# A change to a kernel

A Trainium2 kernel in raw Bass. Each change is traced through the code before it is run; then its result is given, and at the end why.

## The reference

~~~python
import numpy as np
import jax
import jax.numpy as jnp
def _softmax(x, axis=-1):
    return jax.nn.softmax(x, axis=axis)
def _gelu(x):
    return jax.nn.gelu(x, approximate=True)
def _silu(x):
    return jax.nn.silu(x)
def _sigmoid(x):
    return jax.nn.sigmoid(x)
def _layernorm(x, axis=-1, eps=1e-05):
    m = jnp.mean(x, axis=axis, keepdims=True)
    v = jnp.var(x, axis=axis, keepdims=True)
    return (x - m) / jnp.sqrt(v + eps)
def _scatter_add(tgt, idx, src, axis=0):
    return tgt.at[idx].add(src)
def _segment_sum(src, seg, n):
    return jax.ops.segment_sum(src, seg, n)
kernel_name = 'mk_flamingo_gated_d1_seqx_r2_655dac'
def setup_inputs(seed: int=0):
    np.random.seed(seed)
    _w = jnp.asarray
    def _rec_inputs():
        import jax
        import jax.numpy as jnp
        _rk = jax.random.key(seed)
        x = -0.0003929 + 0.9999 * jax.random.normal(jax.random.fold_in(_rk, 1), (4, 2048, 512), jnp.float32)
        _lenS = 2048 - jax.random.randint(jax.random.fold_in(_rk, 7), (4,), 0, max(1, 2048 // 4) + 1, jnp.int32)
        _lenS2 = 77 - jax.random.randint(jax.random.fold_in(_rk, 8), (4,), 0, max(1, 77 // 4) + 1, jnp.int32)
        _ctx_768P = jax.random.normal(jax.random.fold_in(_rk, 11), (4, 16, 384), jnp.float32)
        _ctx_768c = jax.random.dirichlet(jax.random.fold_in(_rk, 511), 0.3 * jnp.ones((16,), jnp.float32), (4, 77))
        _ctx_768t = jnp.einsum('bsk,bkd->bsd', _ctx_768c, _ctx_768P)
        _ctx_768t = _ctx_768t * jax.lax.rsqrt(jnp.mean(jnp.square(_ctx_768t)) + 1e-12) * 0.953939
        ctx_768 = 2.09791e-05 + 1.00001 * (_ctx_768t + 0.3 * jax.random.normal(jax.random.fold_in(_rk, 611), (4, 77, 384), jnp.float32))
        _g = jax.random.normal(jax.random.fold_in(_rk, 9001), (2, 1), jnp.float32)
        _g = jnp.sign(_g) * jnp.maximum(jnp.abs(_g), 1.0) + (_g == 0) * 1.0
        g_xattn = _g[0]
        g_ffn = _g[1]
        return (x, ctx_768, g_xattn, g_ffn)
    x, ctx_768, g_xattn, g_ffn = _rec_inputs()
    def _L0_xattn_setup():
        import jax, jax.numpy as jnp
        import numpy as np
        HEADS = 8
        DIM_HEAD = 64
        QUERY_DIM = 512
        CONTEXT_DIM = 384
        INNER = HEADS * DIM_HEAD
        key = jax.random.key(seed)
        ks = jax.random.split(key, 7)
        B, Sq, Skv = (4, 2048, 512)
        x = jax.random.normal(ks[0], (B, Sq, QUERY_DIM), dtype=jnp.float32)
        context = jax.random.normal(ks[1], (B, Skv, CONTEXT_DIM), dtype=jnp.float32)
        Wq = jax.random.normal(ks[2], (QUERY_DIM, INNER), dtype=jnp.float32) * QUERY_DIM ** (-0.5)
        Wk = jax.random.normal(ks[3], (CONTEXT_DIM, INNER), dtype=jnp.float32) * CONTEXT_DIM ** (-0.5)
        Wv = jax.random.normal(ks[4], (CONTEXT_DIM, INNER), dtype=jnp.float32) * CONTEXT_DIM ** (-0.5)
        Wo = jax.random.normal(ks[5], (INNER, QUERY_DIM), dtype=jnp.float32) * INNER ** (-0.5)
        bo = jax.random.normal(ks[6], (QUERY_DIM,), dtype=jnp.float32) * 0.01
        return {'x': x, 'context': context, 'Wq': Wq, 'Wk': Wk, 'Wv': Wv, 'Wo': Wo, 'bo': bo}
    _L0_xattn_all = _L0_xattn_setup()
    _L0_xattn_in = {k: v for k, v in _L0_xattn_all.items() if k in ('Wq', 'Wk', 'Wv', 'Wo', 'bo')}
    del _L0_xattn_all
    def _L0_ffn_setup():
        import jax, jax.numpy as jnp
        import numpy as np
        EPS = 1e-05
        def act_quant(x):
            scale = 127.0 / jnp.clip(jnp.max(jnp.abs(x), axis=-1, keepdims=True), EPS, None)
            q = jnp.clip(jnp.round(x * scale), -128.0, 127.0) / scale
            return x + jax.lax.stop_gradient(q - x)
        def weight_quant(w):
            scale = 1.0 / jnp.clip(jnp.mean(jnp.abs(w)), EPS, None)
            q = jnp.clip(jnp.round(w * scale), -1.0, 1.0) / scale
            return w + jax.lax.stop_gradient(q - w)
        def bitlinear(x, w):
            return act_quant(x) @ weight_quant(w).T
        key = jax.random.key(seed)
        k1, k2, k3, k4 = jax.random.split(key, 4)
        H, I = (512, 2048)
        B, S = (4, 2048)
        init = 0.02
        x = jax.random.normal(k1, (B, S, H), dtype=jnp.float32)
        w_gate = jax.random.normal(k2, (I, H), dtype=jnp.float32) * init
        w_up = jax.random.normal(k3, (I, H), dtype=jnp.float32) * init
        w_down = jax.random.normal(k4, (H, I), dtype=jnp.float32) * init
        return {'x': x, 'w_gate': w_gate, 'w_up': w_up, 'w_down': w_down}
    _L0_ffn_all = _L0_ffn_setup()
    _L0_ffn_in = {k: v for k, v in _L0_ffn_all.items() if k in ('w_gate', 'w_up', 'w_down')}
    del _L0_ffn_all
    return {'x': x, 'ctx_768': ctx_768, 'g_xattn': g_xattn, 'g_ffn': g_ffn, 'L0_xattn_Wq': _L0_xattn_in['Wq'], 'L0_xattn_Wk': _L0_xattn_in['Wk'], 'L0_xattn_Wv': _L0_xattn_in['Wv'], 'L0_xattn_Wo': _L0_xattn_in['Wo'], 'L0_xattn_bo': _L0_xattn_in['bo'], 'L0_ffn_w_gate': _L0_ffn_in['w_gate'], 'L0_ffn_w_up': _L0_ffn_in['w_up'], 'L0_ffn_w_down': _L0_ffn_in['w_down']}
def reference(x, ctx_768, g_xattn, g_ffn, L0_xattn_Wq, L0_xattn_Wk, L0_xattn_Wv, L0_xattn_Wo, L0_xattn_bo, L0_ffn_w_gate, L0_ffn_w_up, L0_ffn_w_down):
    import jax
    import jax.numpy as jnp
    def _L0_xattn_ref(x, context, Wq, Wk, Wv, Wo, bo):
        import jax, jax.numpy as jnp
        import numpy as np
        HEADS = 8
        DIM_HEAD = 64
        QUERY_DIM = 512
        CONTEXT_DIM = 384
        INNER = HEADS * DIM_HEAD
        B, Sq, _ = x.shape
        h, d = (HEADS, DIM_HEAD)
        scale = d ** (-0.5)
        q = (x @ Wq).reshape(B, Sq, h, d).transpose(0, 2, 1, 3)
        k = (context @ Wk).reshape(B, -1, h, d).transpose(0, 2, 1, 3)
        v = (context @ Wv).reshape(B, -1, h, d).transpose(0, 2, 1, 3)
        scores = jnp.einsum('bhid,bhjd->bhij', q, k) * scale
        attn = jax.nn.softmax(scores, axis=-1)
        out = jnp.einsum('bhij,bhjd->bhid', attn, v)
        out = out.transpose(0, 2, 1, 3).reshape(B, Sq, h * d)
        return out @ Wo + bo
    def _L0_ffn_ref(x, w_gate, w_up, w_down):
        import jax, jax.numpy as jnp
        import numpy as np
        EPS = 1e-05
        def act_quant(x):
            scale = 127.0 / jnp.clip(jnp.max(jnp.abs(x), axis=-1, keepdims=True), EPS, None)
            q = jnp.clip(jnp.round(x * scale), -128.0, 127.0) / scale
            return x + jax.lax.stop_gradient(q - x)
        def weight_quant(w):
            scale = 1.0 / jnp.clip(jnp.mean(jnp.abs(w)), EPS, None)
            q = jnp.clip(jnp.round(w * scale), -1.0, 1.0) / scale
            return w + jax.lax.stop_gradient(q - w)
        def bitlinear(x, w):
            return act_quant(x) @ weight_quant(w).T
        g = bitlinear(x, w_gate)
        u = bitlinear(x, w_up)
        h = jnp.square(jax.nn.relu(g)) * u
        return bitlinear(h, w_down)
    x = x + jnp.tanh(g_xattn[0]) * _L0_xattn_ref(_layernorm(x, axis=-1), ctx_768, L0_xattn_Wq, L0_xattn_Wk, L0_xattn_Wv, L0_xattn_Wo, L0_xattn_bo)
    x = x + jnp.tanh(g_ffn[0]) * _L0_ffn_ref(_layernorm(x, axis=-1), L0_ffn_w_gate, L0_ffn_w_up, L0_ffn_w_down)
    return x
_drawn_inputs = setup_inputs
def setup_inputs(seed=0):
    import zlib
    import numpy as np
    out = dict(_drawn_inputs(seed))
    spreads = {}
    factors = {'L0_xattn_bo': 7.812}
    for name, (base, spread) in spreads.items():
        noise = np.random.default_rng([zlib.crc32(name.encode()), seed]).standard_normal(out[name].shape)
        drawn = base * np.exp(spread * noise) if base else spread * noise
        out[name] = jnp.asarray(drawn.astype(out[name].dtype))
    for name, factor in factors.items():
        out[name] = (out[name] * factor).astype(out[name].dtype)
    return out
~~~

## The kernel

This version passes the check below. Parts that the changes do not touch are left out, as marked.

~~~python
from contextlib import ExitStack
import concourse.bass as bass
from concourse import mybir
ALU = mybir.AluOpType
ACT = mybir.ActivationFunctionType
AX = mybir.AxisListType.X
F32 = mybir.dt.float32
F32R = mybir.dt.float32r
BF16 = mybir.dt.bfloat16
I16 = mybir.dt.int16
P = 128
BATCH, SEQ, DIM = 4, 2048, 512
KEYS, CTX = 77, 384
HEADS, HEAD = 8, 64
INNER = HEADS * HEAD
FFN = 2048
TILES = BATCH * SEQ // P
TILES_PER_BATCH = SEQ // P
QUAD = 4
QUADS = TILES // QUAD
BATCH_QUADS = TILES_PER_BATCH // QUAD
DC = DIM // P
CC = CTX // P
HP = HEADS // 2
PAIR_KEYS = 2 * KEYS
ALL_KEYS = HEADS * KEYS
HALF_KEYS = ALL_KEYS // 2
KC = -(-ALL_KEYS // P)
LAST_ROWS = ALL_KEYS - (KC - 1) * P
PROBS = KC * P
FC = FFN // P
HALF = FFN // 2
WEIGHT = DC * FFN
PIECES = 4
PIECE = WEIGHT // PIECES
# ... lines 36 to 53 left out
def gated_block(nc, x_tok, x_feat, ctx_t, wk, wv, wq_t, wo, bo, gates, wg_t, wu_t, wd_t, out, a_scr, v_scr):
    with ExitStack() as keep:
        def sb(name, shape, dt):
            return keep.enter_context(nc.sbuf_tensor(name, shape, dt))
        kept = Kept()
        kept.ident_f = sb("ident_f", [P, P], F32)
        kept.ident_b = sb("ident_b", [P, P], BF16)
        kept.neg_half = sb("neg_half", [P, 1], F32)
        kept.w_gate = sb("w_gate", [P, DC, FFN], BF16)
        kept.w_up = sb("w_up", [P, DC, FFN], BF16)
        kept.w_down = sb("w_down", [P, FC, DIM], BF16)
        kept.hidden_unit = sb("hidden_unit", [P, 1], F32)
        kept.down_unit = sb("down_unit", [P, 1], F32)
        kept.down_inv = sb("down_inv", [P, 1], F32)
        kept.a_raw = sb("a_raw", [P, DC, ALL_KEYS], F32)
        kept.v_raw = sb("v_raw", [P, KC, DIM], F32)
        kept.xf_sb = sb("xf_sb", [P, 2, DC, P], F32)
        kept.staged = sb("staged", [P, WEIGHT], F32)
        with nc.sbuf_tensor("staged_up", [P, WEIGHT], F32) as kept.staged_up:
            pass
# ... lines 74 to 83 stand in the diff
        kept.xf_high_done = keep.enter_context(nc.semaphore("xf_high_done"))
        kept.xf_low_done = keep.enter_context(nc.semaphore("xf_low_done"))
        kept.scores_done = keep.enter_context(nc.semaphore("scores_done"))
        prepare(nc, x_tok, x_feat, ctx_t, wk, wv, wq_t, wo, bo, gates, wg_t, wu_t, wd_t, a_scr, v_scr, kept)
        run_tiles(nc, x_tok, x_feat, out, a_scr, v_scr, kept)
def prepare(nc, x_tok, x_feat, ctx_t, wk, wv, wq_t, wo, bo, gates, wg_t, wu_t, wd_t, a_scr, v_scr, kept):
    ident_f, ident_b, neg_half, w_gate, w_up = kept.ident_f, kept.ident_b, kept.neg_half, kept.w_gate, kept.w_up
    hidden_unit, down_unit, down_inv, staged, staged_up = kept.hidden_unit, kept.down_unit, kept.down_inv, kept.staged, kept.staged_up
    a_raw, v_raw, a_sb, x_sb, xf_sb, xf_high, xf_low = (kept.a_raw, kept.v_raw, kept.a_sb, kept.x_sb, kept.xf_sb,
                                                        kept.xf_high, kept.xf_low)
    s_ps, x_loaded, xf_loaded = kept.s_ps, kept.x_loaded, kept.xf_loaded
    a_high_done, a_split_done, scores_done = kept.a_high_done, kept.a_split_done, kept.scores_done
    xf_high_done, xf_low_done = kept.xf_high_done, kept.xf_low_done
    with ExitStack() as ctx:
        def sb(name, shape, dt):
            return ctx.enter_context(nc.sbuf_tensor(name, shape, dt))
        def sem(name):
            return ctx.enter_context(nc.semaphore(name))
# ... lines 102 to 129 left out
        v_ps = ctx.enter_context(nc.psum_tensor("v_ps", [P, 4, 512], F32))
        value_banks = [v_ps[:, q, 0:BATCH * KEYS] for q in range(HP)]
        misc_ps = v_ps[:, 3, :]
        V_RING = 3
# ... lines 134 to 458 left out
def run_tiles(nc, x_tok, x_feat, out, a_scr, v_scr, kept):
    ident_f, ident_b, neg_half = kept.ident_f, kept.ident_b, kept.neg_half
    w_gate, w_up, w_down, staged = kept.w_gate, kept.w_up, kept.w_down, kept.staged
    hidden_unit, down_unit, down_inv = kept.hidden_unit, kept.down_unit, kept.down_inv
    a_raw, v_raw, a_sb, x_sb, xf_sb, xf_high, xf_low = (kept.a_raw, kept.v_raw, kept.a_sb, kept.x_sb, kept.xf_sb,
                                                        kept.xf_high, kept.xf_low)
    s_ps, x_loaded, xf_loaded = kept.s_ps, kept.x_loaded, kept.xf_loaded
    a_high_done, a_split_done, scores_done = kept.a_high_done, kept.a_split_done, kept.scores_done
    xf_high_done, xf_low_done = kept.xf_high_done, kept.xf_low_done
    x_tok = x_tok.rearrange("(k o) p d -> k o p d", o=QUAD)
    x_feat = x_feat.rearrange("(k o) p c t -> k o p c t", o=QUAD)
    out = out.rearrange("(k o) p d -> k o p d", o=QUAD)
    with ExitStack() as ctx:
        def sb(name, shape, dt):
            return ctx.enter_context(nc.sbuf_tensor(name, shape, dt))
        def sem(name):
            return ctx.enter_context(nc.semaphore(name))
        v_sb = sb("v_sb", [P, 2, KC, DIM], F32R)
        probs = sb("probs", [P, PROBS], F32)
# ... lines 478 to 483 stand in the diff
        stats1 = sb("stats1", [P, 6], F32)
        mean_var1 = sb("mean_var1", [P, 2], F32)
        var_eps1 = sb("var_eps1", [P, 1], F32)
        rstd1 = sb("rstd1", [P, 1], F32)
# ... lines 488 to 514 left out
        h_marked = staged[:, 3 * FFN:4 * FFN]
        gu_ps = ctx.enter_context(nc.psum_tensor("gu_ps", [P, 2, 2, 512], F32))
# ... lines 517 to 537 stand in the diff
        centred_done, x_max_done, x_top_done = sem("centred_done"), sem("x_max_done"), sem("x_top_done")
        x_inv_done, x_scale_done, x_marked_done = sem("x_inv_done"), sem("x_scale_done"), sem("x_marked_done")
# ... lines 540 to 543 left out
        relu_done = [sem(f"relu_done{n}") for n in range(2)]
# ... lines 545 to 557 left out
        ones_placed = sem("ones_placed")
        class Step:
# ... lines 560 to 568 left out
            def before(self, d):
                return self.count(d)
            def through(self, d):
                return self.count(d + 1)
            def par(self, d):
                return (self.o + d) % 2
            def ring(self, d):
                return (self.o + d) % QUAD
            def quad(self, d):
                return self.k + (self.o + d) // QUAD
            def loads(self, d):
                return 16 * (QUAD // 2) * self.k + 16 * ((self.o + d) // 2 + 1)
            def turns_before(self, d):
# ... lines 582 to 587 stand in the diff
                return self.fixed and QUAD * self.k + self.o == t
            def has(self, d):
                return not self.fixed or 0 <= QUAD * self.k + self.o + d < TILES
        SP_VALUES = (-1, 0, 1, 2, 3)
        def wait(eng, s, value):
# ... lines 593 to 599 stand in the diff
                step(Step(eng, t // QUAD, t % QUAD))
        def steps(eng, step, values):
            first_steps(eng, step)
            with eng.Fori(1, QUADS - 1) as k:
                for o in range(QUAD):
                    step(Step(eng, k, o, values))
            last_steps(eng, step)
        def steps_by_batch(eng, step, values, split_keys, split_values):
            first_steps(eng, step)
            with eng.Fori(1, BATCH) as b:
                with eng.Fori(1, BATCH_QUADS - 1) as j:
                    for o in range(QUAD):
# ... lines 612 to 619 stand in the diff
                    step(Step(eng, k + 1, o, values))
            with eng.Fori(QUADS - BATCH_QUADS + 1, QUADS - 1) as k:
                for o in range(QUAD):
                    step(Step(eng, k, o, values))
            last_steps(eng, step)
        with nc.Block() as block:
            @block.sync
            def _(sp):
                def load_folded(b):
                    sp.wait_ge(a_split_done, DC * b)
                    sp.dma_start(a_raw[:, :, :], a_scr[b]).then_inc(a_loaded, 16)
                    sp.wait_ge(v_split_done, KC * b)
                    sp.dma_start(v_raw[:, 0:KC - 1, :], v_scr[b, :, 0:KC - 1, :]).then_inc(v_loaded, 16)
                    sp.dma_start(v_raw[0:LAST_ROWS + 1, KC - 1, :], v_scr[b, 0:LAST_ROWS + 1, KC - 1, :]).then_inc(v_loaded, 16)
# ... lines 634 to 640 stand in the diff
                    sp.nop(nofuse=True)
                    sp.dma_start_transpose(hq_t[:, n * FC // 2:(n + 1) * FC // 2, :],
                                           hq[:, n * HALF:(n + 1) * HALF]).then_inc(hq_turned[n], 16)
                def turn_input(s, d):
                    wait(sp, xq_done, s.through(d))
# ... lines 646 to 652 stand in the diff
                        sp.dma_start(out[s.quad(-2), s.ring(-2)], y_sb[:, s.par(-2), :]).then_inc(y_stored[s.par(-2)], 16)
# ... lines 654 to 670 stand in the diff
                        load_folded(1)
                with sp.Fori(1, BATCH - 1) as b:
                    with sp.Fori(1, BATCH_QUADS + 1) as j:
                        for o in range(QUAD):
                            step(Step(sp, (b - 1) * BATCH_QUADS + j, o, SP_VALUES))
                    load_folded(b + 1)
                with sp.Fori(QUADS - 2 * BATCH_QUADS + 1, QUADS - 1) as k:
                    for o in range(QUAD):
                        step(Step(sp, k, o, SP_VALUES))
                last_steps(sp, step)
                for n in range(2):
# ... lines 682 to 688 stand in the diff
                                            xf_high[:, s.par(d), :, :].bitcast(F32), ALU.subtract).then_inc(xf_low_done, 1)
                def split_keys(b):
                    for c in range(DC):
                        pool.wait_ge(a_high_done, DC * b + c + 1)
                        nc.gpsimd.tensor_tensor(a_sb[:, 1, c, :], a_raw[:, c, :], a_sb[:, 0, c, :].bitcast(F32),
                                                ALU.subtract).then_inc(a_split_done, 1)
                def split_values(b, chunks=range(KC)):
                    for c in chunks:
                        rows = slice(0, P if c < KC - 1 else LAST_ROWS + 1)
                        pool.wait_ge(v_high_done, KC * b + c + 1)
                        nc.gpsimd.tensor_tensor(v_sb[rows, 1, c, :], v_raw[rows, c, :], v_sb[rows, 0, c, :].bitcast(F32),
                                                ALU.subtract).then_inc(v_split_done, 1)
                def root(ready, s, d, rstd, var_eps, done):
                    wait(pool, ready, s.through(d))
                    nc.gpsimd.tensor_tensor(rstd[:, :], var_eps[:, :], neg_half[:, :], ALU.pow).then_inc(done, 1)
                def normalise(s, d):
                    wait(pool, inv_done, s.through(d))
# ... lines 706 to 728 stand in the diff
                    wait(act, xf_loaded[s.par(d)], s.loads(d))
                    wait(act, scores_done, s.before(d - 1))
                    nc.scalar.activation(xf_high[:, s.par(d), :, :], xf_sb[:, s.par(d), :, :], ACT.Copy).then_inc(xf_high_done, 1)
                def split_keys(b):
                    act.wait_ge(a_loaded, 16 * b)
                    act.wait_ge(scores_done, TILES_PER_BATCH * b)
                    for c in range(DC):
                        nc.scalar.activation(a_sb[:, 0, c, :], a_raw[:, c, :], ACT.Copy).then_inc(a_high_done, 1)
                def split_values(b):
# ... lines 738 to 742 left out
                def scale_down(p):
                    cols = slice(PIECE * p, PIECE * (p + 1))
                    nc.scalar.activation(staged[:, cols], staged[:, cols], ACT.Copy, scale=down_inv[:, 0:1]).then_inc(weight_scaled, 1)
                def exponentials(s, d):
                    wait(act, rstd1_done, s.through(d))
                    wait(act, shifted, s.through(d))
                    nc.scalar.activation(probs_used, probs_used, ACT.Exp, scale=rstd1[:, 0:1]).then_inc(exp_done, 1)
                def relu_half(s, n):
# ... lines 751 to 754 left out
                    if at_end:
                        act.wait_ge(square_done[0], TILES)
                    nc.scalar.activation(relu, last_gate_ps if at_end else gate_ps, ACT.Relu).then_inc(relu_done[n], 1)
                def square_half(s, n):
# ... lines 759 to 768 stand in the diff
                    if s.opens(-d):
                        wait(act, weight_done, PIECES)
                    for n in range(2):
                        cols = slice(n * HALF, (n + 1) * HALF)
                        nc.scalar.activation(h_marked[:, cols], hidden[:, cols], ACT.Copy, bias=ROUND,
                                             scale=h_scale[:, 0:1]).then_inc(h_marked_done[n], 1)
                def mark_last():
                    act.wait_ge(h_scale_done, TILES)
                    nc.scalar.activation(h_marked[:, 1536:FFN], hidden[:, 1536:FFN], ACT.Copy, bias=MARKED,
                                         scale=h_scale[:, 0:1]).then_inc(last_marked[3], 1)
                def take_last(q):
                    act.wait_ge(last_turned[q], 1)
                    act.wait_ge(down_done, TILES - 1)
                    nc.scalar.activation(hq_t[:, 4 * q:4 * (q + 1), :], last_turned_ps[q].bitcast(I16).rearrange("p (c n) -> p c n", c=4),
                                         ACT.Copy, bias=-LOW_MARK).then_inc(last_ready[q], 1)
                def unmark_hidden(s, d):
                    wait(act, h_marked_done[1], s.through(d))
                    wait(act, hq_turned[1], s.turns_before(d))
                    nc.scalar.activation(hq[:, HALF:FFN], h_marked[:, HALF:FFN], ACT.Copy, bias=-ROUND).then_inc(hq_done[1], 1)
                def mark_input(s, d):
                    wait(act, x_scale_done, s.through(d))
                    wait(act, xq_done, s.before(d))
# ... lines 791 to 798 stand in the diff
                        take_last(1)
                    elif s.has(-1):
                        mark_hidden(s, -1)
                    if s.has(0):
                        relu_half(s, 0)
# ... lines 804 to 845 stand in the diff
                    wait(pe, v_split_done, s.batch_chunks(d, KC))
                    for c in range(KC):
                        rows = P if c < KC - 1 else LAST_ROWS + 1
                        for pt, v in ((pt_high, 0), (pt_high, 1), (pt_low, 0)):
                            last = nc.tensor.matmul(o_ps[:, :], pt[0:rows, P * c:P * (c + 1)], v_sb[0:rows, v, c, :],
                                                    start=(c == 0 and pt is pt_high and v == 0),
                                                    stop=(c == KC - 1 and pt is pt_low))
                    last.then_inc(attn_done, 1)
                def gate_up(s, n):
                    if n == 0:
                        wait(pe, xq_turned, s.turns(0))
                    at_end = s.opens(TILES - 1) and n == 1
                    if not at_end:
                        wait(pe, hidden_done[1 - n], s.count(n))
# ... lines 860 to 866 stand in the diff
                            for c in range(DC):
                                last = nc.tensor.matmul(target[:, q, :], xq_t[:, s.par(0), c, :], w[:, c, cols],
                                                        start=(c == 0), stop=(c == DC - 1))
                        last.then_inc(done[n], 1)
# ... lines 871 to 881 left out
                def turn_last(q):
                    pe.wait_ge(last_marked[q], 1)
                    for c in range(4):
                        at = 512 * q + P * c
                        last = nc.tensor.transpose(last_turned_ps[q][:, P * c:P * (c + 1)], h_bits[:, at:at + P, 0], ident_b[:, :])
                    last.then_inc(last_turned[q], 1)
                def down_last():
                    pe.wait_ge(y_done, TILES - 1)
                    for q in range(4):
                        pe.wait_ge(last_ready[q], 1)
                        for c in range(4 * q, 4 * (q + 1)):
# ... lines 893 to 906 stand in the diff
                        for q in range(4):
                            turn_last(q)
# ... lines 909 to 915 stand in the diff
                    dve.wait_ge(ones_placed, 1)
                    wait(dve, stats_done, s.through(d))
# ... lines 918 to 925 stand in the diff
                    wait(dve, scores_done, s.through(d))
                    nc.vector.tensor_reduce(score_max[:, :].rearrange("p (s h) -> p s h", s=2), scores,
# ... lines 928 to 934 stand in the diff
                    wait(dve, exp_done, s.through(d))
                    nc.vector.tensor_reduce(prob_sum[:, :], probs_by_head, axis=AX, op=ALU.add).then_inc(sums_done, 1)
                    wait(dve, sums_done, s.through(d))
# ... lines 938 to 944 stand in the diff
                    wait(dve, square_done[n], s.through(0))
                    wait(dve, up_done[n], s.through(0))
                    wait(dve, h_marked_done[n], s.before(0))
# ... lines 948 to 950 left out
                def top_half(s, n):
                    cols = slice(HALF * n, HALF * (n + 1))
# ... lines 953 to 955 left out
                def hidden_scales(s):
# ... lines 957 to 966 left out
                    nc.vector.tensor_scalar(y_scale[:, s.par(0):s.par(0) + 1], h_top[:, :], down_unit[:, 0:1], None,
# ... lines 968 to 976 stand in the diff
                    wait(dve, x_marked_done, s.before(d))
                    nc.vector.tensor_scalar(centred[:, :], here, mean_var2[:, 0:1], None, ALU.subtract).then_inc(centred_done, 1)
                    nc.vector.tensor_scalar(var_eps2[:, :], mean_var2[:, 1:2], EPS, None, ALU.add).then_inc(var2_ready, 1)
# ... lines 980 to 1001 left out
                def mark_last(q):
                    dve.wait_ge(h_scale_done, TILES)
                    dve.wait_ge(hq_done[1], TILES - 1)
                    cols = slice(512 * q, 512 * (q + 1))
                    nc.vector.tensor_scalar(h_marked[:, cols], hidden[:, cols], h_scale[:, 0:1], MARKED,
                                            ALU.mult, ALU.add).then_inc(last_marked[q], 1)
                def take_last(q):
                    dve.wait_ge(last_turned[q], 1)
                    dve.wait_ge(down_done, TILES - 1)
                    nc.vector.tensor_scalar(hq_t[:, 4 * q:4 * (q + 1), :],
                                            last_turned_ps[q].bitcast(I16).rearrange("p (c n) -> p c n", c=4),
                                            -LOW_MARK, None, ALU.add).then_inc(last_ready[q], 1)
# ... lines 1014 to 1017 left out
                def finish(s, d):
                    wait(dve, down_done, s.through(d))
                    wait(dve, y_scale_done, s.through(d))
                    wait(dve, y_stored[s.par(d)], s.loads(d) - 16)
                    nc.vector.scalar_tensor_tensor(y_sb[:, s.par(d), :], y_ps[:, :], y_scale[:, s.par(d):s.par(d) + 1],
                                                   x1[:, s.ring(d), :], ALU.mult, ALU.add).then_inc(y_done, 1)
                def ternary_down(p):
                    cols = slice(PIECE * p, PIECE * (p + 1))
                    wait(dve, weight_scaled, p + 1)
                    nc.vector.tensor_scalar(staged[:, cols], staged[:, cols], 1.0, -1.0, ALU.min, ALU.max).then_inc(weight_clipped, 1)
                    wait(dve, weight_clipped, p + 1)
# ... lines 1029 to 1053 stand in the diff
                        hidden_half(s, 0)
# ... lines 1055 to 1082 stand in the diff
    import concourse.bacc as bacc
    from concourse.bass_utils import run_bass_kernel_spmd
# ... lines 1085 to 1088 left out
    arrays = {
        "x_tok": np.ascontiguousarray(tiles),
# ... lines 1091 to 1096 left out
        "bo": np.asarray(L0_xattn_bo).reshape(1, DIM),
        "gates": np.concatenate([np.asarray(g_xattn), np.asarray(g_ffn)]).reshape(1, 2),
        "wg_t": rows(np.asarray(L0_ffn_w_gate).T).reshape(P, WEIGHT),
# ... lines 1100 to 1106 stand in the diff
    args.append(nc.dram_tensor("v_scr", [BATCH, P, KC, DIM], F32, kind="Internal").ap())
    gated_block(nc, *args)
    r = run_bass_kernel_spmd(nc, [{f"in_{n}": a for n, a in arrays.items()}], core_ids=[0])
    return np.asarray(r.results[0]["y"]).reshape(BATCH, SEQ, DIM)
~~~

## The check

Each version is built for the chip and then run in the instruction-level simulator with its race detector on. The run must end, and the outputs must be finite and agree with the reference within bounds. A version can fail by a data race, a semaphore race, a deadlock, NaN or inf, wrong values, a read of memory that it has not written, or a refusal by the build. The simulator fills memory that was never written with NaN and refuses most reads of bytes that still belong to an earlier tile.

## Change 1, to the kernel above

~~~diff
--- before.py
+++ after.py
@@ -74,10 +74,10 @@
         kept.a_sb = sb("a_sb", [P, 2, DC, ALL_KEYS], F32R)
         kept.xf_high = sb("xf_high", [P, 2, DC, P], F32R)
         kept.xf_low = sb("xf_low", [P, 2, DC, P], F32R)
-        kept.x_sb = sb("x_sb", [P, 2, DIM], F32)
-        sb("staged_up_rest", [P, WEIGHT - 2 * DC * ALL_KEYS - 4 * DC * P - 2 * DIM], F32)
+        sb("staged_up_rest", [P, WEIGHT - 2 * DC * ALL_KEYS - 4 * DC * P], F32)
+        kept.x_sb = sb("x_sb", [P, QUAD, DIM], F32)
         kept.s_ps = keep.enter_context(nc.psum_tensor("s_ps", [P, 2, 512], F32))
-        kept.x_loaded = [keep.enter_context(nc.semaphore(f"x_loaded{n}")) for n in range(2)]
+        kept.x_loaded = [keep.enter_context(nc.semaphore(f"x_loaded{n}")) for n in range(QUAD)]
         kept.xf_loaded = [keep.enter_context(nc.semaphore(f"xf_loaded{n}")) for n in range(2)]
         kept.a_high_done = keep.enter_context(nc.semaphore("a_high_done"))
         kept.a_split_done = keep.enter_context(nc.semaphore("a_split_done"))
@@ -478,6 +478,9 @@
         score_max = sb("score_max", [P, HEADS], F32)
         prob_sum = sb("prob_sum", [P, HEADS], F32)
         prob_inv = sb("prob_inv", [P, HEADS], F32)
+        planes = sb("planes", [P, 2 * PROBS], I16)
+        planes_t = sb("planes_t", [P, 2 * KC, P], I16)
+        probs_t = sb("probs_t", [P, PROBS], F32)
         pt_high = sb("pt_high", [P, PROBS], F32R)
         pt_low = sb("pt_low", [P, PROBS], F32R)
         x1 = sb("x1", [P, QUAD, DIM], F32)
@@ -517,21 +520,26 @@
         o_ps = ctx.enter_context(nc.psum_tensor("o_ps", [P, 512], F32))
         y_ps = ctx.enter_context(nc.psum_tensor("y_ps", [P, 512], F32))
         scores = s_ps[:, :, 0:HALF_KEYS].rearrange("p s (h j) -> p s h j", j=KEYS)
-        pt_ps = s_ps[:, :, :].rearrange("p s n -> p (s n)")
         gate_ps = gu_ps[:, 0, :, :].rearrange("p s n -> p (s n)")
         up_ps = gu_ps[:, 1, :, :].rearrange("p s n -> p (s n)")
-        last_gate_ps, last_up_ps = pt_ps, gate_ps
+        first_pt_ps = gate_ps[:, 0:PROBS]
+        last_gate_ps, last_up_ps = s_ps[:, :, :].rearrange("p s n -> p (s n)"), gate_ps
         last_turned_ps = [bank[:, 0:256].bitcast(BF16) for bank in (o_ps, s_ps[:, 0, :], s_ps[:, 1, :], gu_ps[:, 1, 0, :])]
         h_bits = h_marked[:, :].bitcast(BF16).rearrange("p (n two) -> p n two", two=2)
         probs_used = probs[:, 0:ALL_KEYS]
         probs_by_half = probs_used.rearrange("p (s h j) -> p s h j", s=2, j=KEYS)
         probs_by_head = probs_used.rearrange("p (h j) -> p h j", j=KEYS)
+        probs_halves = probs[:, :].bitcast(I16).rearrange("p (n w) -> p w n", w=2)
+        planes_by_half = planes[:, :].rearrange("p (w n) -> p w n", w=2)
+        planes_t_by_half = planes_t[:, :, :].rearrange("p (w c) n -> p w (c n)", w=2)
+        probs_t_halves = probs_t[:, :].bitcast(I16).rearrange("p (n w) -> p w n", w=2)
         y_stored = [sem(f"y_stored{n}") for n in range(2)]
         a_loaded, v_loaded = sem("a_loaded"), sem("v_loaded")
         v_high_done, v_split_done = sem("v_high_done"), sem("v_split_done")
         max_done, shifted, exp_done = sem("max_done"), sem("shifted"), sem("exp_done")
         sums_done, inv_done, probs_ready = sem("sums_done"), sem("inv_done"), sem("probs_ready")
-        pt_done, pt_high_done, pt_low_done = sem("pt_done"), sem("pt_high_done"), sem("pt_low_done")
+        probs_left, probs_turned, probs_joined = sem("probs_left"), sem("probs_turned"), sem("probs_joined")
+        pt_high_done, pt_low_done = sem("pt_high_done"), sem("pt_low_done")
         attn_done, x1_done = sem("attn_done"), sem("x1_done")
         stats1_done, aggr1_done, var1_ready, rstd1_done = sem("stats1_done"), sem("aggr1_done"), sem("var1_ready"), sem("rstd1_done")
         stats2_done, aggr2_done, var2_ready, rstd2_done = sem("stats2_done"), sem("aggr2_done"), sem("var2_ready"), sem("rstd2_done")
@@ -582,6 +590,8 @@
                 return 16 * QUAD * self.k + 16 * (self.o + d)
             def turns(self, d):
                 return self.turns_before(d + 1)
+            def ring_loads(self, d):
+                return 16 * self.k + 16 * ((self.o + d) // QUAD + 1)
             def batch_chunks(self, d, chunks):
                 return chunks * (self.quad(d) // BATCH_QUADS) + chunks
             def opens(self, t):
@@ -593,7 +603,7 @@
             if not isinstance(value, int) or value > 0:
                 eng.wait_ge(s, value)
         def first_steps(eng, step):
-            for t in range(-1, QUAD):
+            for t in range(-2, QUAD):
                 step(Step(eng, t // QUAD, t % QUAD))
         def last_steps(eng, step):
             for t in range(TILES - QUAD, TILES + 2):
@@ -612,8 +622,8 @@
                         step(Step(eng, (b - 1) * BATCH_QUADS + j, o, values))
                 k = (b - 1) * BATCH_QUADS + (BATCH_QUADS - 1)
                 step(Step(eng, k, 0, values))
+                split_keys(b)
                 step(Step(eng, k, 1, values))
-                split_keys(b)
                 step(Step(eng, k, 2, values), split_values, b)
                 step(Step(eng, k, 3, values))
                 for o in range(QUAD):
@@ -634,7 +644,7 @@
                 def load_xf(s, d):
                     sp.dma_start(xf_sb[:, s.par(d), :, :], x_feat[s.quad(d), s.ring(d)]).then_inc(xf_loaded[s.par(d)], 16)
                 def load_x(s, d):
-                    sp.dma_start(x_sb[:, s.par(d), :], x_tok[s.quad(d), s.ring(d)]).then_inc(x_loaded[s.par(d)], 16)
+                    sp.dma_start(x_sb[:, s.ring(d), :], x_tok[s.quad(d), s.ring(d)]).then_inc(x_loaded[s.ring(d)], 16)
                 def turn_hidden(s, d, n):
                     wait(sp, hq_done[n], s.through(d))
                     wait(sp, down_done, s.before(d))
@@ -646,7 +656,19 @@
                     wait(sp, up_done[1], s.before(d - 1))
                     sp.nop(nofuse=True)
                     sp.dma_start_transpose(xq_t[:, s.par(d), :, :], xq[:, :]).then_inc(xq_turned, 16)
+                def turn_probs(s, d):
+                    wait(sp, probs_left, s.through(d))
+                    wait(sp, probs_joined, s.before(d - 1))
+                    sp.nop(nofuse=True)
+                    sp.dma_start_transpose(planes_t[:, :, :].bitcast(BF16), planes[:, :].bitcast(BF16)).then_inc(probs_turned, 16)
                 def step(s):
+                    if s.has(4):
+                        wait(sp, xf_low_done, s.through(2))
+                        load_xf(s, 4)
+                        wait(sp, x1_done, s.through(0))
+                        load_x(s, 4)
+                    if s.has(2) and not s.opens(-2):
+                        turn_probs(s, 2)
                     if s.has(-2):
                         wait(sp, y_done, s.through(-2))
                         sp.nop(nofuse=True)
@@ -654,17 +676,10 @@
                     if s.has(-1) and not s.opens(TILES):
                         turn_hidden(s, -1, 0)
                         turn_hidden(s, -1, 1)
-                    if s.has(4):
-                        wait(sp, xf_low_done, s.through(2))
-                        load_xf(s, 4)
-                    if s.has(3):
-                        wait(sp, x1_done, s.through(1))
-                        load_x(s, 3)
                     if s.has(1):
                         turn_input(s, 1)
-                start = Step(sp, 0, 0)
-                load_xf(start, 2)
-                step(Step(sp, -1, QUAD - 1))
+                for t in range(-2, 0):
+                    step(Step(sp, -1, QUAD + t))
                 for o in range(QUAD):
                     step(Step(sp, 0, o))
                     if o == 0:
@@ -682,7 +697,7 @@
                     sp.wait_ge(y_stored[n], 16 * TILES // 2)
             @block.gpsimd
             def _(pool):
-                nc.gpsimd.memset(probs[:, ALL_KEYS:ALL_KEYS + 1], 1.0).then_inc(ones_placed, 1)
+                nc.gpsimd.memset(probs[:, ALL_KEYS:PROBS], 1.0).then_inc(ones_placed, 1)
                 def low_part(s, d):
                     wait(pool, xf_high_done, s.through(d))
                     nc.gpsimd.tensor_tensor(xf_low[:, s.par(d), :, :], xf_sb[:, s.par(d), :, :],
@@ -706,23 +721,23 @@
                     inv = prob_inv[:, :].rearrange("p (h u) -> p h u", u=1).to_broadcast([P, HEADS, KEYS])
                     nc.gpsimd.tensor_tensor(probs_by_head, probs_by_head, inv, ALU.mult).then_inc(probs_ready, 1)
                 def step(s, split=None, b=None):
-                    if s.has(2):
-                        root(var1_ready, s, 2, rstd1, var_eps1, rstd1_done)
                     if s.has(3):
-                        low_part(s, 3)
+                        root(var1_ready, s, 3, rstd1, var_eps1, rstd1_done)
+                    if s.has(4):
+                        low_part(s, 4)
                     if s.has(1):
                         root(var2_ready, s, 1, rstd2, var_eps2, rstd2_done)
                     if split is not None:
                         split(b, range(3))
-                    if s.has(2):
-                        normalise(s, 2)
+                    if s.has(3):
+                        normalise(s, 3)
                     if split is not None:
                         split(b, range(3, KC))
                 start = Step(pool, 0, 0)
                 root(var1_ready, start, 0, rstd1, var_eps1, rstd1_done)
+                normalise(start, 0)
                 split_values(0)
-                normalise(start, 0)
-                steps_by_batch(pool, step, (2, 3, 4), split_keys, split_values)
+                steps_by_batch(pool, step, (2, 3, 4, 5), split_keys, split_values)
             @block.scalar
             def _(act):
                 def high_part(s, d):
@@ -759,10 +774,23 @@
                     wait(act, relu_done[n], s.through(0))
                     wait(act, hidden_done[1 - n], s.count(n))
                     nc.scalar.activation(relu_sq, relu, ACT.Square).then_inc(square_done[n], 1)
+                def part_probs(s, d):
+                    wait(act, probs_ready, s.through(d))
+                    wait(act, probs_turned, s.turns_before(d - 1))
+                    nc.scalar.activation(planes_by_half, probs_halves, ACT.Copy).then_inc(probs_left, 1)
+                def join_probs(s, d):
+                    wait(act, probs_turned, s.turns_before(d))
+                    wait(act, pt_low_done, s.before(d))
+                    nc.scalar.activation(probs_t_halves, planes_t_by_half, ACT.Copy).then_inc(probs_joined, 1)
                 def probs_high(s, d):
-                    wait(act, pt_done, s.through(d))
+                    source = probs_t[:, :]
+                    if s.opens(-d):
+                        act.wait_ge(probs_left, 1)
+                        source = first_pt_ps
+                    else:
+                        wait(act, probs_joined, s.before(d))
                     wait(act, attn_done, s.before(d))
-                    nc.scalar.activation(pt_high[:, :], pt_ps[:, 0:PROBS], ACT.Copy).then_inc(pt_high_done, 1)
+                    nc.scalar.activation(pt_high[:, :], source, ACT.Copy).then_inc(pt_high_done, 1)
                 def mark_hidden(s, d):
                     wait(act, h_scale_done, s.through(d))
                     wait(act, hq_done[0], s.before(d))
@@ -791,8 +819,8 @@
                     nc.scalar.activation(x_marked[:, :], centred[:, :], ACT.Copy, bias=ROUND,
                                          scale=x_scale[:, 0:1]).then_inc(x_marked_done, 1)
                 def step(s, split=None, b=None):
-                    if s.has(1):
-                        probs_high(s, 1)
+                    if s.has(2) and not s.opens(-2):
+                        part_probs(s, 2)
                     if s.opens(TILES):
                         mark_last()
                         take_last(0)
@@ -804,42 +832,46 @@
                         square_half(s, 0)
                     if s.has(-1) and not s.opens(TILES):
                         unmark_hidden(s, -1)
-                    if s.has(3):
-                        high_part(s, 3)
-                    if s.opens(-1):
-                        scale_down(2)
-                        scale_down(3)
+                    if s.has(2):
+                        if not s.opens(-2):
+                            join_probs(s, 2)
+                        probs_high(s, 2)
+                    if s.has(4):
+                        high_part(s, 4)
                     if split is not None:
                         split(b)
                     if s.has(1):
                         mark_input(s, 1)
                     if s.has(0):
                         relu_half(s, 1)
-                    if s.has(2):
-                        exponentials(s, 2)
+                    if s.has(3):
+                        exponentials(s, 3)
+                    if s.opens(-2):
+                        scale_down(2)
+                        scale_down(3)
                     if s.has(0):
                         square_half(s, 1)
                 start = Step(act, 0, 0)
+                exponentials(start, 0)
                 split_values(0)
-                exponentials(start, 0)
                 scale_down(0)
                 scale_down(1)
-                steps_by_batch(act, step, (-1, 0, 1, 2, 3, 4), split_keys, split_values)
+                steps_by_batch(act, step, (-1, 0, 1, 2, 3, 4, 5), split_keys, split_values)
             @block.tensor
             def _(pe):
                 def make_scores(s, d):
                     wait(pe, xf_low_done, s.through(d))
-                    wait(pe, pt_low_done, s.before(d))
+                    wait(pe, shifted, s.before(d))
                     wait(pe, a_split_done, s.batch_chunks(d, DC))
                     for c in range(DC):
                         last = multiply_scores(nc, s_ps, xf_high[:, s.par(d), :, :], xf_low[:, s.par(d), :, :], a_sb, c)
                     last.then_inc(scores_done, 1)
-                def transpose_probs(s, d):
-                    wait(pe, probs_ready, s.through(d))
+                def transpose_first():
+                    pe.wait_ge(probs_ready, 1)
                     for c in range(KC):
-                        cols = P if c < KC - 1 else LAST_ROWS + 1
-                        last = nc.tensor.transpose(pt_ps[0:cols, P * c:P * (c + 1)], probs[:, P * c:P * c + cols], ident_f[:, :])
-                    last.then_inc(pt_done, 1)
+                        cols = slice(P * c, P * (c + 1))
+                        last = nc.tensor.transpose(first_pt_ps[:, cols], probs[:, cols], ident_f[:, :])
+                    last.then_inc(probs_left, 1)
                 def attend(s, d):
                     wait(pe, pt_low_done, s.through(d))
                     wait(pe, x1_done, s.before(d))
@@ -860,7 +892,7 @@
                     for m, w, done in ((0, w_gate, gate_done), (1, w_up, up_done)):
                         target = gu_ps[:, m, :, :]
                         if at_end:
-                            pe.wait_ge((pt_low_done, relu_done[0])[m], TILES)
+                            pe.wait_ge((shifted, relu_done[0])[m], TILES)
                             target = (s_ps[:, :, :], gu_ps[:, 0, :, :])[m]
                         for q in range(2):
                             cols = slice(HALF * n + 512 * q, HALF * n + 512 * (q + 1))
@@ -893,14 +925,14 @@
                             last = nc.tensor.matmul(y_ps[:, :], hq_t[:, c, :], w_down[:, c, :], start=(c == 0), stop=(c == FC - 1))
                     last.then_inc(down_done, 1)
                 def step(s):
-                    if s.has(1):
-                        transpose_probs(s, 1)
                     if s.has(0):
                         gate_up(s, 0)
                     if s.has(1):
                         attend(s, 1)
-                    if s.has(2):
-                        make_scores(s, 2)
+                    if s.has(3):
+                        make_scores(s, 3)
+                    if s.opens(-2):
+                        transpose_first()
                     if s.has(0):
                         gate_up(s, 1)
                     if s.opens(TILES):
@@ -909,7 +941,7 @@
                         down_last()
                     elif s.has(-1):
                         down(s, -1)
-                steps(pe, step, (-1, 0, 1, 2, 3))
+                steps(pe, step, (-1, 0, 1, 2, 3, 4))
             @block.vector
             def _(dve):
                 def aggregate(mean_var, stats, stats_done, s, d, aggr_done):
@@ -918,8 +950,8 @@
                     nc.vector.bn_aggr(mean_var[:, :], stats[:, :]).then_inc(aggr_done, 1)
                     wait(dve, aggr_done, s.through(d))
                 def input_stats(s, d):
-                    wait(dve, x_loaded[s.par(d)], s.loads(d))
-                    nc.vector.bn_stats(stats1[:, :], x_sb[:, s.par(d), :]).then_inc(stats1_done, 1)
+                    wait(dve, x_loaded[s.ring(d)], s.ring_loads(d))
+                    nc.vector.bn_stats(stats1[:, :], x_sb[:, s.ring(d), :]).then_inc(stats1_done, 1)
                     aggregate(mean_var1, stats1, stats1_done, s, d, aggr1_done)
                     nc.vector.tensor_scalar(var_eps1[:, :], mean_var1[:, 1:2], EPS, None, ALU.add).then_inc(var1_ready, 1)
                 def top_scores(s, d):
@@ -928,7 +960,7 @@
                                             axis=AX, op=ALU.max).then_inc(max_done, 1)
                 def shift_scores(s, d):
                     wait(dve, max_done, s.through(d))
-                    wait(dve, pt_done, s.before(d))
+                    wait(dve, probs_left, s.before(d))
                     top = score_max[:, :].rearrange("p (s h u) -> p s h u", s=2, u=1).to_broadcast([P, 2, HEADS // 2, KEYS])
                     nc.vector.tensor_tensor(probs_by_half, scores, top, ALU.subtract).then_inc(shifted, 1)
                 def sum_probs(s, d):
@@ -938,7 +970,8 @@
                     nc.vector.reciprocal(prob_inv[:, :], prob_sum[:, :]).then_inc(inv_done, 1)
                 def probs_low(s, d):
                     wait(dve, pt_high_done, s.through(d))
-                    nc.vector.tensor_tensor(pt_low[:, :], pt_ps[:, 0:PROBS], pt_high[:, :].bitcast(F32),
+                    source = first_pt_ps if s.opens(-d) else probs_t[:, :]
+                    nc.vector.tensor_tensor(pt_low[:, :], source, pt_high[:, :].bitcast(F32),
                                             ALU.subtract).then_inc(pt_low_done, 1)
                 def hidden_half(s, n):
                     cols = slice(HALF * n, HALF * (n + 1))
@@ -968,9 +1001,9 @@
                                             ALU.mult).then_inc(y_scale_done, 1)
                 def add_attention(s, d):
                     wait(dve, attn_done, s.through(d))
-                    wait(dve, x_loaded[s.par(d)], s.loads(d))
+                    wait(dve, x_loaded[s.ring(d)], s.ring_loads(d))
                     here = x1[:, s.ring(d), :]
-                    nc.vector.tensor_tensor(here, x_sb[:, s.par(d), :], o_ps[:, :], ALU.add).then_inc(x1_done, 1)
+                    nc.vector.tensor_tensor(here, x_sb[:, s.ring(d), :], o_ps[:, :], ALU.add).then_inc(x1_done, 1)
                     wait(dve, x1_done, s.through(d))
                     nc.vector.bn_stats(stats2[:, :], here).then_inc(stats2_done, 1)
                     aggregate(mean_var2, stats2, stats2_done, s, d, aggr2_done)
@@ -1029,25 +1062,16 @@
                     nc.vector.tensor_scalar(w_down[:, :, :].rearrange("p c n -> p (c n)")[:, cols], staged[:, cols],
                                             ROUND, -ROUND, ALU.add, ALU.add).then_inc(weight_done, 1)
                 def step(s):
-                    if s.opens(-1):
-                        ternary_down(0)
                     if s.has(1):
                         probs_low(s, 1)
-                    if s.opens(TILES):
-                        for q in range(3):
-                            mark_last(q)
-                    if s.has(-2):
+                    if s.has(-2) and not s.opens(TILES):
                         finish(s, -2)
-                    if s.opens(TILES):
-                        for q in range(2, 4):
-                            take_last(q)
-                    if s.has(2):
-                        input_stats(s, 2)
+                    if s.has(3):
+                        input_stats(s, 3)
                     if s.has(-1) and not s.opens(TILES):
                         unmark_hidden(s, -1)
-                    if s.opens(-1):
-                        ternary_down(1)
-                        ternary_down(2)
+                    if s.opens(-2):
+                        ternary_down(0)
                     if s.opens(0):
                         ternary_down(3)
                     if s.has(0):
@@ -1055,28 +1079,38 @@
                     if s.has(1):
                         add_attention(s, 1)
                         input_scale(s, 1)
-                    if s.has(2):
-                        top_scores(s, 2)
+                    if s.has(3):
+                        top_scores(s, 3)
                     if s.has(1):
                         unmark_input(s, 1)
-                    if s.has(2):
-                        shift_scores(s, 2)
+                    if s.opens(-1):
+                        ternary_down(2)
+                    if s.has(3):
+                        shift_scores(s, 3)
                     if s.has(0):
                         top_half(s, 0)
                     if s.has(1):
                         hidden_unit_scale(s, 1)
-                    if s.has(2):
-                        sum_probs(s, 2)
+                    if s.has(3):
+                        sum_probs(s, 3)
+                    if s.opens(-2):
+                        ternary_down(1)
                     if s.has(0):
                         hidden_half(s, 1)
                         top_half(s, 1)
                         hidden_scales(s)
+                    if s.opens(TILES):
+                        for q in range(3):
+                            mark_last(q)
+                        finish(s, -2)
+                        for q in range(2, 4):
+                            take_last(q)
                 start = Step(dve, 0, 0)
                 input_stats(start, 0)
                 top_scores(start, 0)
                 shift_scores(start, 0)
                 sum_probs(start, 0)
-                steps(dve, step, (-2, -1, 0, 1, 2, 3))
+                steps(dve, step, (-2, -1, 0, 1, 2, 3, 4))
 def kernel(x, ctx_768, g_xattn, g_ffn, L0_xattn_Wq, L0_xattn_Wk, L0_xattn_Wv, L0_xattn_Wo, L0_xattn_bo,
            L0_ffn_w_gate, L0_ffn_w_up, L0_ffn_w_down):
     import numpy as np
@@ -1100,7 +1134,7 @@
         "wu_t": rows(np.asarray(L0_ffn_w_up).T).reshape(P, WEIGHT),
         "wd_t": rows(np.asarray(L0_ffn_w_down).T).reshape(P, WEIGHT),
     }
-    nc = bacc.Bacc("TRN2", target_bir_lowering=False, num_devices=1)
+    nc = bacc.Bacc("TRN2", target_bir_lowering=False, num_devices=1, dynamic_dma_scratch_size=1024)
     args = [nc.dram_tensor(f"in_{n}", a.shape, mybir.dt.from_np(a.dtype), kind="ExternalInput").ap() for n, a in arrays.items()]
     args.append(nc.dram_tensor("y", [TILES, P, DIM], F32, kind="ExternalOutput").ap())
     args.append(nc.dram_tensor("a_scr", [BATCH, P, DC, ALL_KEYS], F32, kind="Internal").ap())
~~~

### Trace

1. Hunks in order.
 - Kept buffers: `x_sb` becomes `[P, QUAD, DIM]`, moved after `staged_up_rest`. `x_loaded` has four semaphores.
 - New SBUF tensors `planes`, `planes_t` and `probs_t`. `pt_ps` goes, and `first_pt_ps` lies on `gate_ps`.
 - `pt_done` becomes `probs_left`, `probs_turned` and `probs_joined`.
 - `ring_loads` is added, first steps start at -2, and `split_keys(b)` moves ahead of o = 1.
 - SP: loads are reordered and `turn_probs` is added. Pool: the memset widens, and d moves from 2 to 3 for `root` on `var1_ready` and for `normalise`, and from 3 to 4 for `low_part`.
 - ACT: `part_probs` and `join_probs` are added. PE: only tile 0's probabilities are transposed there, and scores use d = 3.
 - DVE: new sources, and `ternary_down`, `mark_last` and `finish` move.
 - `dynamic_dma_scratch_size=1024`.

2. Space. `x_sb` adds 4*512*4 = 8192 B outside the overlay. The overlay stays at 19712 + 4096 + 4096 + 4864 = 32768 B, exactly `staged_up`. The three new tensors are 2560 B each. Growth is 15872 B. If the scratch was the 16 KiB carveout the Trainium skill's SBUF page gives, 15360 B come back, so net growth is 512 B. The total needs left-out allocations and cannot be formed. The visible DMAs are issued by SP, which is HWDGE and, by the DMA page, has no SBUF ring.

3. Layout of the turned probabilities. PROBS = 640, KC = 5, LAST_ROWS = 104. `planes[t, w*640+n]` holds half w of `probs[t, n]`. The transpose gives `planes_t[p, 5w+c, t] = planes[t, 640w+128c+p]`. `join_probs` writes it to `probs_t[p, 128c+t]`, half w. This is the order `attend` reads, `pt[0:rows, P*c:P*(c+1)]`. Signed 16-bit values survive the fp32 datapath exactly. Both ACT operands are SBUF, so the narrow-write rule for PSUM does not apply.

4. Do columns 617 to 639 have a writer? `memset(probs[:, ALL_KEYS:PROBS], 1.0)` writes 616 to 639. DVE does `dve.wait_ge(ones_placed, 1)` before shifting, and `probs_ready` follows through exp and inverse, so PE and ACT read after it.

5. The probability chain, with T = S+2.
 - `part_probs` waits `turns_before(1)` = 16(T-1). Transposes run for tiles 1 to T-1, exactly T-1 of them. `planes` is free.
 - `turn_probs` waits `probs_left` >= T+1 (PE once, ACT T times) and `probs_joined` >= T-1 (tiles 1 to T-1). `planes_t` is free.
 - `join_probs` waits 16T and `pt_low_done` >= T, so DVE has finished with `probs_t`.
 - `probs_high` waits `probs_joined` >= T and `attn_done` >= T.
 - For T = 1, 2 and 63 these counts are all attainable, and no increment beyond them is needed.

6. Can PE's and ACT's increments of `probs_left` meet the same wait? ACT's first `part_probs` is at step -1. Step -2 on ACT holds `act.wait_ge(probs_left, 1)`, reached only through PE's `transpose_first`. The two are ordered, and the other waits have definite values. On `probs_turned`, transpose T+1 waits for ACT's part T+1, which waited for the full 16T. No partial DMA counts mix.

7. Tile 0 through PSUM. `first_pt_ps` covers 640 floats: four 128-column outputs in one bank and the fifth in the next, none crossing a bank. ACT reads after `probs_left`, and DVE after `pt_high_done`. Could `gate_up(0,0)` overwrite it early? It waits `xq_turned` for tile 0, behind x1, attention and `pt_low_done`. DVE's read is therefore complete, and the bank is never shared at once.

8. `s_ps`. `make_scores(T)` waits `shifted` >= T. The shift of T-1 is the last reader, and its maximum was awaited through `max_done`. At the end, gate half 1 of tile 63 waits `shifted` >= 64 before using `s_ps`. That holds, since nothing writes probabilities there now.

9. `x_sb` ring. Tile T waits `16*(T//4+1)` on semaphore T%4. At S = 0 tile 4 is loaded after `x1_done` >= 1, and tile 0's readers on DVE are done. Steps -2 and -1 load tiles 2 and 3. Tiles 0 and 1 must come from `prepare`, whose lines are left out; rings 0 and 1 equal their old parities.

10. `xf` prologue. The old start loaded tile 2 by `load_xf(start, 2)` and tile 3 at step -1. Now d = 4 at steps -2 and -1 does both. `high_part(4)` waits `scores_done` >= S+3, covering tile S+2, which shares its slot. Counts lie within the value tuples: SP -1 to 3, ACT to 5, pool 2 to 5, PE -1 to 4, DVE -2 to 4.

11. Deadlock, first trips. ACT does exponentials 0 before values, and pool normalises 0 before values. PE step -2 makes scores of tile 1 with `shifted` >= 1, then transposes tile 0. DVE's shift of tile 1 waits `probs_left` >= 1. ACT's `probs_high(0)` unblocks, then exponentials 1, then `scale_down(2)`. DVE's `ternary_down(1)` needs two scaled pieces, both from the start; piece 2 is needed only at step -1. No cycle.

12. Deadlock, middle S. ACT's part of S+2 needs pool step S-1. SP's turn follows loads whose waits belong to steps S-1 and earlier. ACT's join needs that turn and DVE's first instruction, `probs_low(S+1)`. `probs_high` needs PE's attend of S+1, which needs the same `probs_low`. DVE's shift of S+3 needs scores S+3 and ACT's part; the sum needs exponentials, after relu half 1, whose gate needs `hidden_half(s, 0)` issued earlier. This runs forward.

13. Batch edge, b = 1. Scores of tile 16 are made at S = 13, o = 1. `split_keys` needs `scores_done` >= 16, met by tile 15 at S = 12, o = 0. It now sits between o = 0 and o = 1, as required. Left at its old place it would have blocked. Values are split at S = 14 after `probs_high(16)`, which waited `attn_done` >= 16; tile 16 attends at S = 15.

14. The tail. At S = 64 DVE runs `mark_last`, then `finish(62)`, then `take_last`. The other branches are off at that step, so the order is unchanged.

15. `ternary_down(2)` now follows tile 0's `add_attention`. If `centred` or `x_marked` lay in piece 2 of `staged` this would corrupt. Their allocations are left out; the printed alias, `h_marked`, is piece 3 and waits `weight_done`.

16. Low planes viewed as BF16 in the transpose can hold NaN bit patterns (exponent all ones). The move carries bits only and both ends are I16 for ACT. The Trainium skill does not say a transpose alters them. Whether a finite check looks at that DMA is unknown, so this stays possible.

17. Weighing: no certain fault is met. Unsettled are the space total, piece 2's aliases and the BF16 view of raw bits. The riskiest new access is the reuse of `planes` and `planes_t`, closed by `wait(act, probs_turned, s.turns_before(d - 1))` and `wait(sp, probs_joined, s.before(d - 1))`. The forecast is a pass.

Verdict before the run: it passes the check (chance of passing: 69 in 100).

### Result

The version produced NaN or inf.

~~~text
NonfiniteError: planes has 297 nan elements, 0.1812744140625%
~~~

## Trying a fix

Step 16 found it. 297 of 163840 elements (128 x 1280, 0.1812744140625%) are NaN: `planes` holds raw I16 halves, and `turn_probs` reads them through `planes[:, :].bitcast(BF16)`. The transpose has to carry them as the integers that both activations use, with no bit changed.

~~~diff
--- before.py
+++ after.py
@@ -661,5 +661,5 @@
                     wait(sp, probs_joined, s.before(d - 1))
                     sp.nop(nofuse=True)
-                    sp.dma_start_transpose(planes_t[:, :, :].bitcast(BF16), planes[:, :].bitcast(BF16)).then_inc(probs_turned, 16)
+                    sp.dma_start_transpose(planes_t[:, :, :], planes[:, :]).then_inc(probs_turned, 16)
                 def step(s):
                     if s.has(4):
~~~

An I16 element has no NaN pattern, so the two views now describe the data truly, while shapes, bytes, waits and space stay the same. The main risk is a refusal by the build: the Trainium skill's DMA page lists bf16 and fp16 for the ucode transpose path, and no printed transpose is known to take I16. The run stopped early, so a later fault could also still be hidden. Chance of passing: 66 in 100.

The patched version passed the check.

The pass confirms that the BF16 views were what the check rejected, and shows that the build takes an I16 transpose, the risk named in the forecast. The simulated bytes and waits are as before, so the patch quiets the check and changes no data, order or overlap; nothing of the change is given up. No other printed DMA views raw halves as floats. The patched version was not run on a chip.

## Why change 1 failed

The rule comes from the check's message and the passing repair together: to pass this check, raw bits that a DMA moves through a float view must hold no NaN patterns, even when the move changes no bit. Low halves are mantissa bits and nearly arbitrary, so some have a BF16 exponent field of all ones with a nonzero fraction. The former kernel turned the probabilities as whole fp32 values on PE, where no half of them was read as a float.

Harm on a chip is unlikely: the Trainium skill's DMA page says that the X-bar reorders data on the write side and reserves casts for SWDGE.

The trace in hindsight. Step 16 went wrong in its weighing: it stopped at "Whether a finite check looks at that DMA is unknown", and step 17 forecast a pass. It never counted how many such patterns there would be.

The printed code gives the count. In the first turned tile, 128 rows of 616 columns are 78848 low halves. If they are near random, 254 of the 65536 patterns are NaN, which makes about 306, so some are near certain. The check lists "NaN or inf" among its failures beside the demand on the outputs, and `planes[:, :].bitcast(BF16)` declares a float operand. Step 3 had tested only the ACT copies, where the I16 view does keep values exact.

The space growth of step 2 and the counts of steps 5 and 9 hold. The unsettled points about the space total and the aliases of `staged` did not stop the patched version, which has the same lines there and passed.

To carry over. When a change splits fp32 words into 16-bit halves and moves them, check the dtype of each moving operand: a BF16 view of low halves makes about one low half in 256 NaN or inf, which a finite check can reject though the bytes are right.
